# A change to a kernel

A Trainium2 kernel in raw Bass. Each change is traced through the code before it is run; then its result is given, and at the end why.

## The inputs

From the reference program:

~~~python
kernel_name = 'mk_adj_resnorm_d1_adj_r2_044b35'
_drawn_inputs = setup_inputs
def setup_inputs(seed: int=0):
    np.random.seed(seed)
    _w = jnp.asarray
    def _rec_inputs():
        import jax
        import jax.numpy as jnp
        _gk = jax.random.key(seed)
        x = -0.0005207 + 1.001 * jax.random.normal(jax.random.fold_in(_gk, 1), (4096, 128), jnp.float32)
        _a = jax.random.bernoulli(jax.random.fold_in(_gk, 2), 0.00390625, (4096, 4096))
        adj = _a.astype(jnp.int32)
        return (x, adj)
    x, adj = _rec_inputs()
    def _L0_gnn_setup():
        import jax, jax.numpy as jnp
        import numpy as np
        N = 4096
        IN_F = 128
        OUT_F = 128
        ALPHA = 0.2
        NEG_INF = -1000000000000.0
        def _xavier(key, shape, gain=1.414):
            fan_in, fan_out = (shape[0], shape[1])
            bound = gain * np.sqrt(6.0 / (fan_in + fan_out))
            return jax.random.uniform(key, shape, jnp.float32, -bound, bound)
        key = jax.random.key(seed)
        k1, k2, k3, k4 = jax.random.split(key, 4)
        inp = jax.random.normal(k1, (N, IN_F), jnp.float32)
        adj = jax.random.randint(k2, (N, N), 0, 2, jnp.int32)
        W = _xavier(k3, (IN_F, OUT_F))
        a = _xavier(k4, (2 * OUT_F, 1))
        return {'inp': inp, 'adj': adj, 'W': W, 'a': a}
    _L0_gnn_all = _L0_gnn_setup()
    _L0_gnn_in = {k: v for k, v in _L0_gnn_all.items() if k in ('W', 'a')}
    del _L0_gnn_all
    return {'x': x, 'adj': adj, 'L0_gnn_W': _L0_gnn_in['W'], 'L0_gnn_a': _L0_gnn_in['a']}
def setup_inputs(seed=0):
    import zlib
    import numpy as np
    out = dict(_drawn_inputs(seed))
    spreads = {}
    factors = {}
    for name, (base, spread) in spreads.items():
        noise = np.random.default_rng([zlib.crc32(name.encode()), seed]).standard_normal(out[name].shape)
        drawn = base * np.exp(spread * noise) if base else spread * noise
        out[name] = jnp.asarray(drawn.astype(out[name].dtype))
    for name, factor in factors.items():
        out[name] = (out[name] * factor).astype(out[name].dtype)
    return out
~~~

## The kernel

This version passes the check below.

~~~python
from contextlib import ExitStack
import numpy as np
import concourse.bass as bass
from concourse import mybir
F32 = mybir.dt.float32
BF16 = mybir.dt.bfloat16
I32 = mybir.dt.int32
ALU = mybir.AluOpType
ACT = mybir.ActivationFunctionType
AX = mybir.AxisListType
P = 128
N = 4096
TILES = 8
ROWS = TILES * P
CHUNKS = N // ROWS
STEPS = N // P
PAIR = 2
UNITS = STEPS // PAIR
ADJ_RING = 4
BODY = ADJ_RING
TURNS = UNITS // BODY
MASK_RING = 2
P_RING = 4
YW = P + 1
YS = 132
BANK = 512
SLOT = 256
ALPHA = 0.2
LIFT = 60.0
CUT = float(np.exp(np.float64(LIFT + 1.0)))
STEEP = 1.0e6
EPS = 1e-5
def gat_layer(nc, x_rows, x_cols, w_rows, w_cols, a_cols, identity, adj, out):
    with ExitStack() as ctx:
        def sb(name, shape, dt=F32):
            return ctx.enter_context(nc.sbuf_tensor(name, shape, dt))
        def sem(name):
            return ctx.enter_context(nc.semaphore(name))
        xT = sb("xT", [P, N])
        w_ext = sb("w_ext", [P, YW])
        wT = sb("wT", [P, P])
        a_sb = sb("a_sb", [P, 2])
        ident = sb("ident", [P, P])
        ones_row = sb("ones_row", [1, P])
        ones_sq = sb("ones_sq", [P, P])
        wa = sb("wa", [P, 2])
        wa1_wide = sb("wa1_wide", [P, P])
        x_sum = sb("x_sum", [P, 1])
        x_sum_wide = sb("x_sum_wide", [P, P])
        s2 = sb("s2", [P, STEPS])
        part_max = sb("part_max", [P, 1])
        top_one = sb("top_one", [1, 1])
        q_bias = sb("q_bias", [P, 1])
        f_bias = sb("f_bias", [P, 1])
        q = sb("q", [P, STEPS])
        f = sb("f", [P, STEPS])
        r = sb("r", [P, N])
        h_sum = sb("h_sum", [P, P])
        y = sb("y", [P, STEPS * YS])
        adj_ring = sb("adj_ring", [P, ADJ_RING, PAIR, ROWS], I32)
        mask_ring = sb("mask_ring", [P, MASK_RING, PAIR, ROWS], BF16)
        p_ring = sb("p_ring", [P, P_RING, ROWS])
        x_sb = sb("x_sb", [P, 2, ROWS])
        empty = sb("empty", [P, TILES])
        total = sb("total", [P, TILES])
        scale = sb("scale", [P, TILES])
        num = sb("num", [P, ROWS])
        exp_h = sb("exp_h", [P, ROWS])
        relu_h = sb("relu_h", [P, ROWS])
        elu_h = sb("elu_h", [P, ROWS])
        resid = sb("resid", [P, ROWS])
        stats = sb("stats", [P, TILES, 6])
        moments = sb("moments", [P, TILES, 2])
        eps_col = sb("eps_col", [P, 1])
        sigm_bias = sb("sigm_bias", [P, 1])
        std = sb("std", [P, TILES])
        rstd = sb("rstd", [P, TILES])
        res = sb("res", [P, 2, ROWS])
        ps = ctx.enter_context(nc.psum_tensor("ps", [P, 8 * BANK], F32))
        def acc(chunk):
            half = (chunk % 2) * 4 * BANK
            return ps[:, half:half + 4 * BANK].rearrange("p (n c) -> p n c", c=SLOT)
        y3 = y[:, :].rearrange("p (t c) -> p t c", c=YS)
        SPARE = 4 * BANK + YW + 3
        wa_ps = ps[:, SPARE:SPARE + 2]
        s2_ps = ps[:, SPARE + SLOT:SPARE + SLOT + STEPS]
        max_ps = ps[0:1, 0:P]
        top_ps = ps[:, BANK:BANK + 1]
        hsum_ps = ps[:, 2 * BANK:2 * BANK + P]
        w_landed = sem("w_landed")
        xT_landed = [sem(f"xT_landed{c}") for c in range(CHUNKS)]
        adj_landed = [sem(f"adj_landed{s}") for s in range(ADJ_RING)]
        x_landed = [sem("x_landed0"), sem("x_landed1")]
        stored = [sem("stored0"), sem("stored1")]
        consts_set = sem("consts_set")
        wa_summed = sem("wa_summed")
        wa_copied = sem("wa_copied")
        wa_spread = sem("wa_spread")
        xsum_done = sem("xsum_done")
        xsum_spread = sem("xsum_spread")
        s2_summed = sem("s2_summed")
        s2_copied = sem("s2_copied")
        part_max_done = sem("part_max_done")
        max_turned = sem("max_turned")
        top_found = sem("top_found")
        top_spread = sem("top_spread")
        bias_ready = sem("bias_ready")
        qf_ready = sem("qf_ready")
        s1_summed = sem("s1_summed")
        r_raw = sem("r_raw")
        r_ready = sem("r_ready")
        hsum_summed = sem("hsum_summed")
        hsum_copied = sem("hsum_copied")
        h_summed = sem("h_summed")
        y_ready = sem("y_ready")
        mask_ready = sem("mask_ready")
        p_ready = sem("p_ready")
        p_used = sem("p_used")
        empty_found = sem("empty_found")
        total_done = sem("total_done")
        scale_ready = sem("scale_ready")
        num_ready = sem("num_ready")
        exp_ready = sem("exp_ready")
        relu_ready = sem("relu_ready")
        elu_ready = sem("elu_ready")
        resid_ready = sem("resid_ready")
        stats_ready = sem("stats_ready")
        moments_ready = sem("moments_ready")
        std_ready = sem("std_ready")
        rstd_ready = sem("rstd_ready")
        res_ready = sem("res_ready")
        block = ctx.enter_context(nc.Block())
        @block.sync
        def _(sp):
            sp.dma_start(wT[:], w_cols).then_inc(w_landed, 16)
            sp.dma_start(a_sb[:], a_cols).then_inc(w_landed, 16)
            sp.dma_start(w_ext[:, 0:P], w_rows).then_inc(w_landed, 16)
            sp.dma_start(ident[:], identity).then_inc(w_landed, 16)
            for c in range(CHUNKS):
                sp.dma_start(xT[:, c * ROWS:(c + 1) * ROWS], x_cols[:, c * ROWS:(c + 1) * ROWS]).then_inc(xT_landed[c], 16)
            for s in range(ADJ_RING):
                sp.dma_start(adj_ring[:, s], adj[s]).then_inc(adj_landed[s], 16)
            with sp.Fori(1, CHUNKS * TURNS) as turn:
                for s in range(BODY):
                    sp.wait_ge(mask_ready, turn * BODY + (s - ADJ_RING + 1))
                    sp.dma_start(adj_ring[:, s], adj[bass.ds(turn * BODY + s, 1)].rearrange("u p k i -> p (u k) i")
                                 ).then_inc(adj_landed[s], 16)
        @block.gpsimd
        def _(pool):
            for c in range(2):
                pool.dma_start(x_sb[:, c], x_rows[c]).then_inc(x_landed[c], 16)
            for c in range(CHUNKS):
                pool.wait_ge(elu_ready, c + 1)
                pool.wait_ge(x_landed[c % 2], 16 * (c // 2 + 1))
                if c >= 1:
                    pool.wait_ge(res_ready, c)
                nc.gpsimd.tensor_tensor(resid[:], elu_h[:], x_sb[:, c % 2], ALU.add).then_inc(resid_ready, 1)
                if c + 2 < CHUNKS:
                    pool.wait_ge(resid_ready, c + 1)
                    pool.dma_start(x_sb[:, c % 2], x_rows[c + 2]).then_inc(x_landed[c % 2], 16)
                pool.wait_ge(res_ready, c + 1)
                pool.dma_start(out[c], res[:, c % 2]).then_inc(stored[c % 2], 16)
            for s in range(2):
                pool.wait_ge(stored[s], 16 * (CHUNKS // 2))
        @block.scalar
        def _(act):
            act.wait_ge(consts_set, 1)
            act.wait_ge(s2_copied, 1)
            act.wait_ge(bias_ready, 2)
            nc.scalar.activation(q[:], s2[:], ACT.Exp, bias=q_bias[:], scale=1.0 - ALPHA).then_inc(qf_ready, 1)
            nc.scalar.activation(f[:], s2[:], ACT.Exp, bias=f_bias[:], scale=ALPHA).then_inc(qf_ready, 1)
            for c in range(CHUNKS):
                act.wait_ge(s1_summed, c + 1)
                nc.scalar.activation(r[:, c * ROWS:(c + 1) * ROWS], ps[:, (c % 2) * 2 * BANK:(c % 2 + 1) * 2 * BANK], ACT.Exp,
                                     bias=q_bias[:], scale=-(1.0 - ALPHA)).then_inc(r_raw, 1)
            def mask(unit, s, landed):
                act.wait_ge(adj_landed[s], landed)
                nc.scalar.activation(mask_ring[:, s % MASK_RING], adj_ring[:, s], ACT.Sigmoid,
                                     bias=sigm_bias[:], scale=STEEP).then_inc(mask_ready, 1)
            def elu_parts(c):
                act.wait_ge(scale_ready, c + 1)
                act.wait_ge(num_ready, c + 1)
                if c >= 1:
                    act.wait_ge(elu_ready, c)
                for n in range(TILES):
                    cols = slice(n * P, (n + 1) * P)
                    e = nc.scalar.activation(exp_h[:, cols], num[:, cols], ACT.Exp, scale=scale[:, n:n + 1])
                e.then_inc(exp_ready, 1)
                for n in range(TILES):
                    cols = slice(n * P, (n + 1) * P)
                    e = nc.scalar.activation(relu_h[:, cols], num[:, cols], ACT.Relu, scale=scale[:, n:n + 1])
                e.then_inc(relu_ready, 1)
            def deviation(c):
                act.wait_ge(moments_ready, c + 1)
                nc.scalar.activation(std[:], moments[:, :, 1], ACT.Sqrt, bias=eps_col[:]).then_inc(std_ready, 1)
            for c in range(CHUNKS):
                for s in range(BODY):
                    unit = c * UNITS + s
                    if unit >= MASK_RING:
                        act.wait_ge(p_ready, PAIR * (unit - MASK_RING + 1))
                    mask(unit, s, 16 * (c * TURNS + 1))
                    if c >= 1 and s == 0:
                        elu_parts(c - 1)
                    if c >= 1 and s == 2:
                        deviation(c - 1)
                with act.Fori(c * TURNS + 1, (c + 1) * TURNS) as turn:
                    for s in range(BODY):
                        act.wait_ge(p_ready, turn * (PAIR * BODY) + PAIR * (s - MASK_RING + 1))
                        mask(None, s, turn * 16 + 16)
            elu_parts(CHUNKS - 1)
            deviation(CHUNKS - 1)
        @block.vector
        def _(dve):
            nc.vector.memset(ones_row[:], 1.0)
            nc.vector.memset(ones_sq[:], 1.0)
            nc.vector.memset(sigm_bias[:], -0.5 * STEEP)
            nc.vector.memset(eps_col[:], EPS).then_inc(consts_set, 1)
            dve.wait_ge(wa_summed, 1)
            nc.vector.tensor_copy(wa[:], wa_ps).then_inc(wa_copied, 1)
            dve.wait_ge(wa_copied, 1)
            dve.wait_ge(consts_set, 1)
            nc.vector.tensor_scalar(wa1_wide[:], ones_sq[:], wa[:, 0:1], None, ALU.mult).then_inc(wa_spread, 1)
            dve.wait_ge(w_landed, 64)
            nc.vector.tensor_copy(w_ext[:, P:YW], wa[:, 1:2]).then_inc(wa_spread, 1)
            for c in range(CHUNKS):
                dve.wait_ge(xT_landed[c], 16)
            nc.vector.reduce_sum(x_sum[:], xT[:], AX.X).then_inc(xsum_done, 1)
            dve.wait_ge(xsum_done, 1)
            nc.vector.tensor_scalar(x_sum_wide[:], ones_sq[:], x_sum[:, 0:1], None, ALU.mult).then_inc(xsum_spread, 1)
            dve.wait_ge(s2_summed, 1)
            nc.vector.reduce_max(part_max[:], s2_ps, AX.X).then_inc(part_max_done, 1)
            nc.vector.tensor_copy(s2[:], s2_ps).then_inc(s2_copied, 1)
            dve.wait_ge(max_turned, 1)
            nc.vector.reduce_max(top_one[:], max_ps, AX.X).then_inc(top_found, 1)
            dve.wait_ge(top_spread, 1)
            nc.vector.tensor_scalar(q_bias[:], top_ps, -(1.0 - ALPHA), LIFT, ALU.mult, ALU.add).then_inc(bias_ready, 1)
            nc.vector.tensor_scalar(f_bias[:], top_ps, -ALPHA, None, ALU.mult).then_inc(bias_ready, 1)
            dve.wait_ge(hsum_summed, 1)
            nc.vector.tensor_copy(h_sum[:], hsum_ps).then_inc(hsum_copied, 1)
            def cut_r(c):
                cols = r[:, c * ROWS:(c + 1) * ROWS]
                dve.wait_ge(r_raw, c + 1)
                nc.vector.tensor_scalar(cols, cols, CUT, None, ALU.min).then_inc(r_ready, 1)
            def make_y(c):
                t = slice(c * TILES, (c + 1) * TILES)
                dve.wait_ge(h_summed, c + 1)
                dve.wait_ge(qf_ready, 2)
                nc.vector.tensor_tensor(y3[:, t, 0:P], acc(1)[:, :, 0:P],
                                        f[:, t].unsqueeze(2).broadcast_to([P, TILES, P]), ALU.mult).then_inc(y_ready, 1)
                nc.vector.tensor_copy(y3[:, t, P], f[:, t]).then_inc(y_ready, 1)
            cut_r(0)
            make_y(0)
            def weigh(rows, k, q_col):
                slot = k % P_RING
                m = mask_ring[:, (k // PAIR) % MASK_RING, k % PAIR]
                nc.vector.scalar_tensor_tensor(p_ring[:, slot], rows, q_col, m, ALU.max, ALU.mult).then_inc(p_ready, 1)
            def totals(c):
                a = acc(c)
                dve.wait_ge(p_used, (c + 1) * STEPS)
                nc.vector.tensor_scalar(empty[:], a[:, :, P], 0.0, None, ALU.is_equal).then_inc(empty_found, 1)
                dve.wait_ge(empty_found, c + 1)
                nc.vector.scalar_tensor_tensor(total[:], empty[:], float(N), a[:, :, P], ALU.mult, ALU.add).then_inc(total_done, 1)
                dve.wait_ge(total_done, c + 1)
                nc.vector.reciprocal(scale[:], total[:]).then_inc(scale_ready, 1)
                dve.wait_ge(hsum_copied, 1)
                if c >= 1:
                    dve.wait_ge(relu_ready, c)
                for n in range(TILES):
                    u = nc.vector.scalar_tensor_tensor(num[:, n * P:(n + 1) * P], h_sum[:], empty[:, n:n + 1], a[:, n, 0:P],
                                                       ALU.mult, ALU.add)
                u.then_inc(num_ready, 1)
            def elu(c):
                dve.wait_ge(exp_ready, c + 1)
                dve.wait_ge(relu_ready, c + 1)
                if c >= 1:
                    dve.wait_ge(resid_ready, c)
                nc.vector.scalar_tensor_tensor(elu_h[:], exp_h[:], 1.0, relu_h[:], ALU.min, ALU.add).then_inc(elu_ready, 1)
            def row_moments(c):
                dve.wait_ge(resid_ready, c + 1)
                for n in range(TILES):
                    u = nc.vector.bn_stats(stats[:, n], resid[:, n * P:(n + 1) * P])
                u.then_inc(stats_ready, 1)
                dve.wait_ge(stats_ready, c + 1)
                for n in range(TILES):
                    u = nc.vector.bn_aggr(moments[:, n], stats[:, n])
                u.then_inc(moments_ready, 1)
            def normalise(c):
                dve.wait_ge(std_ready, c + 1)
                nc.vector.reciprocal(rstd[:], std[:]).then_inc(rstd_ready, 1)
                dve.wait_ge(rstd_ready, c + 1)
                if c >= 2:
                    dve.wait_ge(stored[c % 2], 16 * (c // 2))
                for n in range(TILES):
                    cols = slice(n * P, (n + 1) * P)
                    u = nc.vector.tensor_scalar(res[:, c % 2, cols], resid[:, cols], moments[:, n, 0:1], rstd[:, n:n + 1],
                                                ALU.subtract, ALU.mult)
                u.then_inc(res_ready, 1)
            for c in range(CHUNKS):
                rows = r[:, c * ROWS:(c + 1) * ROWS]
                dve.wait_ge(r_ready, c + 1)
                for k in range(PAIR * BODY):
                    step = c * STEPS + k
                    if k % PAIR == 0:
                        dve.wait_ge(mask_ready, step // PAIR + 1)
                    if step >= P_RING:
                        dve.wait_ge(p_used, step - P_RING + 1)
                    weigh(rows, k, q[:, k:k + 1])
                    if c == 0 and k in (1, 3, 5):
                        make_y((k + 1) // 2)
                        cut_r((k + 1) // 2)
                    if c >= 1 and k == 0:
                        totals(c - 1)
                    if c >= 1 and k == 3:
                        elu(c - 1)
                    if c >= 1 and k == 4:
                        row_moments(c - 1)
                    if c >= 1 and k == 7:
                        normalise(c - 1)
                with dve.Fori(1, TURNS) as turn:
                    for k in range(PAIR * BODY):
                        if k % PAIR == 0:
                            dve.wait_ge(mask_ready, turn * BODY + (c * UNITS + k // PAIR + 1))
                        dve.wait_ge(p_used, turn * (PAIR * BODY) + (c * STEPS + k - P_RING + 1))
                        weigh(rows, k, q[:, bass.ds(turn * (PAIR * BODY) + k, 1)])
            c = CHUNKS - 1
            totals(c)
            elu(c)
            row_moments(c)
            normalise(c)
        @block.tensor
        def _(pe):
            pe.wait_ge(w_landed, 64)
            nc.tensor.matmul(wa_ps, wT[:], a_sb[:], start=True, stop=True).then_inc(wa_summed, 1)
            pe.wait_ge(wa_copied, 1)
            for t in range(STEPS):
                if t % TILES == 0:
                    pe.wait_ge(xT_landed[t // TILES], 16)
                m = nc.tensor.matmul(s2_ps[:, t:t + 1], xT[:, t * P:(t + 1) * P], wa[:, 1:2], start=True, stop=True)
            m.then_inc(s2_summed, 1)
            pe.wait_ge(part_max_done, 1)
            nc.tensor.transpose(max_ps, part_max[:], ident[:]).then_inc(max_turned, 1)
            pe.wait_ge(xsum_spread, 1)
            nc.tensor.matmul(hsum_ps, x_sum_wide[:], w_ext[:, 0:P], start=True, stop=True).then_inc(hsum_summed, 1)
            pe.wait_ge(top_found, 1)
            nc.tensor.matmul(top_ps, ones_row[:], top_one[:], start=True, stop=True).then_inc(top_spread, 1)
            pe.wait_ge(wa_spread, 2)
            def s1_rows(c):
                for half in range(2):
                    cols = slice(c * ROWS + half * BANK, c * ROWS + (half + 1) * BANK)
                    bank = (c % 2) * 2 + half
                    m = nc.tensor.matmul(ps[:, bank * BANK:(bank + 1) * BANK], wa1_wide[:], xT[:, cols], start=True, stop=True)
                m.then_inc(s1_summed, 1)
            def h_tiles(c):
                for n in range(TILES):
                    t = c * TILES + n
                    m = nc.tensor.matmul(acc(1)[:, n, 0:P], xT[:, t * P:(t + 1) * P], w_ext[:, 0:P], start=True, stop=True)
                m.then_inc(h_summed, 1)
            pe.wait_ge(bias_ready, 2)
            pe.wait_ge(s2_copied, 1)
            s1_rows(0)
            h_tiles(0)
            pe.wait_ge(hsum_copied, 1)
            s1_rows(1)
            for c in (2, 3):
                pe.wait_ge(r_raw, c - 1)
                s1_rows(c)
            pe.wait_ge(r_raw, CHUNKS)
            def add_up(c, k, y_tile, first):
                for n in range(TILES):
                    m = nc.tensor.matmul(acc(c)[:, n, 0:YW], p_ring[:, k % P_RING, n * P:(n + 1) * P], y_tile,
                                         start=(first and n % 2 == 0), stop=True, skip_group_check=True)
                m.then_inc(p_used, 1)
            for c in range(CHUNKS):
                if c >= 2:
                    pe.wait_ge(num_ready, c - 1)
                for k in range(PAIR * BODY):
                    if c == 0 and k == 0:
                        pe.wait_ge(y_ready, 2)
                    pe.wait_ge(p_ready, c * STEPS + k + 1)
                    add_up(c, k, y3[:, k, 0:YW], k == 0)
                    if c == 0 and k in (0, 2, 4):
                        pe.wait_ge(y_ready, k + 2)
                        h_tiles(k // 2 + 1)
                if c == 0:
                    pe.wait_ge(y_ready, 2 * CHUNKS)
                with pe.Fori(1, TURNS) as turn:
                    for k in range(PAIR * BODY):
                        pe.wait_ge(p_ready, turn * (PAIR * BODY) + (c * STEPS + k + 1))
                        add_up(c, k, y[:, bass.ds(turn * (PAIR * BODY * YS) + k * YS, YW)], False)
def kernel(x, adj, L0_gnn_W, L0_gnn_a):
    import concourse.bacc as bacc
    from concourse.bass_utils import run_bass_kernel_spmd
    x, adj, W, a = (np.asarray(v) for v in (x, adj, L0_gnn_W, L0_gnn_a))
    v = adj.reshape(CHUNKS, P, TILES, CHUNKS, P, TILES // PAIR, PAIR)
    v = np.ascontiguousarray(v.transpose(0, 3, 5, 4, 6, 2, 1)).reshape(CHUNKS * UNITS, P, PAIR, ROWS)
    arrays = {
        "x_rows": x.reshape(CHUNKS, P, ROWS),
        "x_cols": np.ascontiguousarray(x.reshape(CHUNKS, P, TILES, P).transpose(3, 0, 2, 1)).reshape(P, N),
        "w_rows": W,
        "w_cols": np.ascontiguousarray(W.T),
        "a_cols": np.ascontiguousarray(a.reshape(2, P).T),
        "identity": np.eye(P, dtype=np.float32),
        "adj": v,
    }
    nc = bacc.Bacc("TRN2", target_bir_lowering=False, num_devices=1)
    aps = [nc.dram_tensor(n, list(v.shape), mybir.dt.from_np(v.dtype), kind="ExternalInput").ap() for n, v in arrays.items()]
    out = nc.dram_tensor("out", [CHUNKS, P, ROWS], F32, kind="ExternalOutput").ap()
    gat_layer(nc, *aps, out)
    result = run_bass_kernel_spmd(nc, [arrays], core_ids=[0])
    return result.results[0]["out"].reshape(N, P)
~~~

## The check

Each version is built for the chip and then run in the instruction-level simulator with its race detector on. The run must end, and the outputs must be finite and agree with the reference within bounds. A version can fail by a data race, a semaphore race, a deadlock, NaN or inf, wrong values, a read of memory that it has not written, or a refusal by the build. The simulator fills memory that was never written with NaN and refuses most reads of bytes that still belong to an earlier tile.

## Change 1, to the kernel above

~~~diff
--- before.py
+++ after.py
@@ -19,8 +19,14 @@
 ADJ_RING = 4
 BODY = ADJ_RING
 TURNS = UNITS // BODY
-MASK_RING = 2
-P_RING = 4
+MASK_RING = BODY
+P_RING = PAIR * BODY
+GROUP = 2
+GROUPS = TILES // GROUP
+GROUPED = 4
+H_AT = [0, 3, 5]
+Y_AT = [2, 5, 7]
+TOTALS_AT = 7
 YW = P + 1
 YS = 132
 BANK = 512
@@ -37,7 +43,7 @@
         def sem(name):
             return ctx.enter_context(nc.semaphore(name))
         xT = sb("xT", [P, N])
-        w_ext = sb("w_ext", [P, YW])
+        w_sb = sb("w_sb", [P, P])
         wT = sb("wT", [P, P])
         a_sb = sb("a_sb", [P, 2])
         ident = sb("ident", [P, P])
@@ -45,9 +51,9 @@
         ones_sq = sb("ones_sq", [P, P])
         wa = sb("wa", [P, 2])
         wa1_wide = sb("wa1_wide", [P, P])
-        x_sum = sb("x_sum", [P, 1])
+        halves = sb("halves", [P, N // 2])
+        table_junk = sb("table_junk", [P, 1])
         x_sum_wide = sb("x_sum_wide", [P, P])
-        s2 = sb("s2", [P, STEPS])
         part_max = sb("part_max", [P, 1])
         top_one = sb("top_one", [1, 1])
         q_bias = sb("q_bias", [P, 1])
@@ -80,26 +86,29 @@
         def acc(chunk):
             half = (chunk % 2) * 4 * BANK
             return ps[:, half:half + 4 * BANK].rearrange("p (n c) -> p n c", c=SLOT)
+        def s1_ps(chunk):
+            bank = 4 + 2 * (chunk % 2)
+            return ps[:, bank * BANK:(bank + 2) * BANK]
         y3 = y[:, :].rearrange("p (t c) -> p t c", c=YS)
-        SPARE = 4 * BANK + YW + 3
-        wa_ps = ps[:, SPARE:SPARE + 2]
-        s2_ps = ps[:, SPARE + SLOT:SPARE + SLOT + STEPS]
-        max_ps = ps[0:1, 0:P]
-        top_ps = ps[:, BANK:BANK + 1]
-        hsum_ps = ps[:, 2 * BANK:2 * BANK + P]
+        last_bank = ps[:, 7 * BANK:8 * BANK]
+        s2_ps = last_bank[:, 0:STEPS]
+        wa_ps = last_bank[:, STEPS:STEPS + 2]
+        top_ps = last_bank[:, STEPS + 2:STEPS + 3]
+        max_ps = last_bank[0:1, P:2 * P]
+        hsum_ps = acc(1)[:, 0, P:2 * P]
         w_landed = sem("w_landed")
         xT_landed = [sem(f"xT_landed{c}") for c in range(CHUNKS)]
         adj_landed = [sem(f"adj_landed{s}") for s in range(ADJ_RING)]
         x_landed = [sem("x_landed0"), sem("x_landed1")]
         stored = [sem("stored0"), sem("stored1")]
+        last_stored = sem("last_stored")
         consts_set = sem("consts_set")
         wa_summed = sem("wa_summed")
         wa_copied = sem("wa_copied")
-        wa_spread = sem("wa_spread")
+        wa1_spread = sem("wa1_spread")
         xsum_done = sem("xsum_done")
         xsum_spread = sem("xsum_spread")
         s2_summed = sem("s2_summed")
-        s2_copied = sem("s2_copied")
         part_max_done = sem("part_max_done")
         max_turned = sem("max_turned")
         top_found = sem("top_found")
@@ -113,9 +122,11 @@
         hsum_copied = sem("hsum_copied")
         h_summed = sem("h_summed")
         y_ready = sem("y_ready")
+        first_mask = sem("first_mask")
         mask_ready = sem("mask_ready")
         p_ready = sem("p_ready")
         p_used = sem("p_used")
+        last_sums = sem("last_sums")
         empty_found = sem("empty_found")
         total_done = sem("total_done")
         scale_ready = sem("scale_ready")
@@ -124,18 +135,16 @@
         relu_ready = sem("relu_ready")
         elu_ready = sem("elu_ready")
         resid_ready = sem("resid_ready")
+        last_resid = sem("last_resid")
         stats_ready = sem("stats_ready")
         moments_ready = sem("moments_ready")
         std_ready = sem("std_ready")
         rstd_ready = sem("rstd_ready")
         res_ready = sem("res_ready")
+        last_res_ready = sem("last_res_ready")
         block = ctx.enter_context(nc.Block())
         @block.sync
         def _(sp):
-            sp.dma_start(wT[:], w_cols).then_inc(w_landed, 16)
-            sp.dma_start(a_sb[:], a_cols).then_inc(w_landed, 16)
-            sp.dma_start(w_ext[:, 0:P], w_rows).then_inc(w_landed, 16)
-            sp.dma_start(ident[:], identity).then_inc(w_landed, 16)
             for c in range(CHUNKS):
                 sp.dma_start(xT[:, c * ROWS:(c + 1) * ROWS], x_cols[:, c * ROWS:(c + 1) * ROWS]).then_inc(xT_landed[c], 16)
             for s in range(ADJ_RING):
@@ -145,11 +154,30 @@
                     sp.wait_ge(mask_ready, turn * BODY + (s - ADJ_RING + 1))
                     sp.dma_start(adj_ring[:, s], adj[bass.ds(turn * BODY + s, 1)].rearrange("u p k i -> p (u k) i")
                                  ).then_inc(adj_landed[s], 16)
+            for half in range(2):
+                cols = slice(half * ROWS // 2, (half + 1) * ROWS // 2)
+                sp.wait_ge(last_res_ready, half + 1)
+                sp.dma_start(out[CHUNKS - 1][:, cols], res[:, (CHUNKS - 1) % 2, cols]).then_inc(last_stored, 16)
+            sp.wait_ge(last_stored, 32)
         @block.gpsimd
         def _(pool):
             for c in range(2):
                 pool.dma_start(x_sb[:, c], x_rows[c]).then_inc(x_landed[c], 16)
             for c in range(CHUNKS):
+                pool.wait_ge(xT_landed[c], 16)
+            width = N // 2
+            nc.gpsimd.tensor_tensor(halves[:, 0:width], xT[:, 0:width], xT[:, width:N], ALU.add).then_inc(xsum_done, 1)
+            folds = 1
+            while width > 1:
+                width //= 2
+                pool.wait_ge(xsum_done, folds)
+                nc.gpsimd.tensor_tensor(halves[:, 0:width], halves[:, 0:width], halves[:, width:2 * width], ALU.add
+                                        ).then_inc(xsum_done, 1)
+                folds += 1
+            pool.wait_ge(xsum_done, folds)
+            pool.wait_ge(consts_set, 1)
+            nc.gpsimd.tensor_scalar(x_sum_wide[:], ones_sq[:], halves[:, 0:1], None, ALU.mult).then_inc(xsum_spread, 1)
+            for c in range(CHUNKS - 1):
                 pool.wait_ge(elu_ready, c + 1)
                 pool.wait_ge(x_landed[c % 2], 16 * (c // 2 + 1))
                 if c >= 1:
@@ -160,55 +188,72 @@
                     pool.dma_start(x_sb[:, c % 2], x_rows[c + 2]).then_inc(x_landed[c % 2], 16)
                 pool.wait_ge(res_ready, c + 1)
                 pool.dma_start(out[c], res[:, c % 2]).then_inc(stored[c % 2], 16)
-            for s in range(2):
-                pool.wait_ge(stored[s], 16 * (CHUNKS // 2))
+            pool.wait_ge(stored[0], 32)
+            pool.wait_ge(stored[1], 16)
         @block.scalar
         def _(act):
+            act.dma_start(wT[:], w_cols).then_inc(w_landed, 16)
+            act.dma_start(a_sb[:], a_cols).then_inc(w_landed, 16)
+            act.dma_start(w_sb[:], w_rows).then_inc(w_landed, 16)
+            act.dma_start(ident[:], identity).then_inc(w_landed, 16)
             act.wait_ge(consts_set, 1)
-            act.wait_ge(s2_copied, 1)
+            nc.scalar.activation(table_junk[:], eps_col[:], ACT.Exp)
             act.wait_ge(bias_ready, 2)
-            nc.scalar.activation(q[:], s2[:], ACT.Exp, bias=q_bias[:], scale=1.0 - ALPHA).then_inc(qf_ready, 1)
-            nc.scalar.activation(f[:], s2[:], ACT.Exp, bias=f_bias[:], scale=ALPHA).then_inc(qf_ready, 1)
-            for c in range(CHUNKS):
+            nc.scalar.activation(q[:], s2_ps, ACT.Exp, bias=q_bias[:], scale=1.0 - ALPHA).then_inc(qf_ready, 1)
+            nc.scalar.activation(f[:], s2_ps, ACT.Exp, bias=f_bias[:], scale=ALPHA).then_inc(qf_ready, 1)
+            def make_r(c):
                 act.wait_ge(s1_summed, c + 1)
-                nc.scalar.activation(r[:, c * ROWS:(c + 1) * ROWS], ps[:, (c % 2) * 2 * BANK:(c % 2 + 1) * 2 * BANK], ACT.Exp,
+                nc.scalar.activation(r[:, c * ROWS:(c + 1) * ROWS], s1_ps(c), ACT.Exp,
                                      bias=q_bias[:], scale=-(1.0 - ALPHA)).then_inc(r_raw, 1)
-            def mask(unit, s, landed):
+            make_r(0)
+            make_r(1)
+            def mask(s, landed, count=1):
                 act.wait_ge(adj_landed[s], landed)
-                nc.scalar.activation(mask_ring[:, s % MASK_RING], adj_ring[:, s], ACT.Sigmoid,
-                                     bias=sigm_bias[:], scale=STEEP).then_inc(mask_ready, 1)
-            def elu_parts(c):
-                act.wait_ge(scale_ready, c + 1)
-                act.wait_ge(num_ready, c + 1)
-                if c >= 1:
-                    act.wait_ge(elu_ready, c)
-                for n in range(TILES):
+                nc.scalar.activation(mask_ring[:, s], adj_ring[:, s], ACT.Sigmoid,
+                                     bias=sigm_bias[:], scale=STEEP).then_inc(mask_ready, count)
+            def elu_parts(g, before, tiles):
+                act.wait_ge(scale_ready, g + 1)
+                act.wait_ge(num_ready, g + 1)
+                if before:
+                    act.wait_ge(elu_ready, before)
+                for n in tiles:
                     cols = slice(n * P, (n + 1) * P)
                     e = nc.scalar.activation(exp_h[:, cols], num[:, cols], ACT.Exp, scale=scale[:, n:n + 1])
                 e.then_inc(exp_ready, 1)
-                for n in range(TILES):
+                for n in tiles:
                     cols = slice(n * P, (n + 1) * P)
                     e = nc.scalar.activation(relu_h[:, cols], num[:, cols], ACT.Relu, scale=scale[:, n:n + 1])
                 e.then_inc(relu_ready, 1)
-            def deviation(c):
-                act.wait_ge(moments_ready, c + 1)
+            def deviation(c, groups):
+                act.wait_ge(moments_ready, groups)
                 nc.scalar.activation(std[:], moments[:, :, 1], ACT.Sqrt, bias=eps_col[:]).then_inc(std_ready, 1)
             for c in range(CHUNKS):
                 for s in range(BODY):
                     unit = c * UNITS + s
+                    if unit == 0:
+                        act.wait_ge(first_mask, 1)
+                        continue
                     if unit >= MASK_RING:
                         act.wait_ge(p_ready, PAIR * (unit - MASK_RING + 1))
-                    mask(unit, s, 16 * (c * TURNS + 1))
-                    if c >= 1 and s == 0:
-                        elu_parts(c - 1)
-                    if c >= 1 and s == 2:
-                        deviation(c - 1)
-                with act.Fori(c * TURNS + 1, (c + 1) * TURNS) as turn:
+                    mask(s, 16 * (c * TURNS + 1), 2 if unit == 1 else 1)
+                def turn_of_masks(turn):
                     for s in range(BODY):
                         act.wait_ge(p_ready, turn * (PAIR * BODY) + PAIR * (s - MASK_RING + 1))
-                        mask(None, s, turn * 16 + 16)
-            elu_parts(CHUNKS - 1)
-            deviation(CHUNKS - 1)
+                        mask(s, turn * 16 + 16)
+                if c >= 1:
+                    elu_parts(c - 1, c - 1, range(TILES))
+                    turn_of_masks(c * TURNS + 1)
+                    deviation(c - 1, c)
+                with act.Fori(c * TURNS + (2 if c >= 1 else 1), (c + 1) * TURNS) as turn:
+                    turn_of_masks(turn)
+                if c == 0:
+                    make_r(2)
+                    make_r(3)
+            nc.scalar.activation(table_junk[:], eps_col[:], ACT.Exp)
+            for g in range(GROUPS):
+                elu_parts(CHUNKS - 1 + g, CHUNKS - 1, range(g * GROUP, (g + 1) * GROUP))
+            nc.scalar.activation(table_junk[:], eps_col[:], ACT.Sqrt)
+            deviation(CHUNKS - 1, CHUNKS - 1 + GROUPS)
         @block.vector
         def _(dve):
             nc.vector.memset(ones_row[:], 1.0)
@@ -219,24 +264,16 @@
             nc.vector.tensor_copy(wa[:], wa_ps).then_inc(wa_copied, 1)
             dve.wait_ge(wa_copied, 1)
             dve.wait_ge(consts_set, 1)
-            nc.vector.tensor_scalar(wa1_wide[:], ones_sq[:], wa[:, 0:1], None, ALU.mult).then_inc(wa_spread, 1)
-            dve.wait_ge(w_landed, 64)
-            nc.vector.tensor_copy(w_ext[:, P:YW], wa[:, 1:2]).then_inc(wa_spread, 1)
-            for c in range(CHUNKS):
-                dve.wait_ge(xT_landed[c], 16)
-            nc.vector.reduce_sum(x_sum[:], xT[:], AX.X).then_inc(xsum_done, 1)
-            dve.wait_ge(xsum_done, 1)
-            nc.vector.tensor_scalar(x_sum_wide[:], ones_sq[:], x_sum[:, 0:1], None, ALU.mult).then_inc(xsum_spread, 1)
+            nc.vector.tensor_scalar(wa1_wide[:], ones_sq[:], wa[:, 0:1], None, ALU.mult).then_inc(wa1_spread, 1)
             dve.wait_ge(s2_summed, 1)
             nc.vector.reduce_max(part_max[:], s2_ps, AX.X).then_inc(part_max_done, 1)
-            nc.vector.tensor_copy(s2[:], s2_ps).then_inc(s2_copied, 1)
             dve.wait_ge(max_turned, 1)
             nc.vector.reduce_max(top_one[:], max_ps, AX.X).then_inc(top_found, 1)
             dve.wait_ge(top_spread, 1)
             nc.vector.tensor_scalar(q_bias[:], top_ps, -(1.0 - ALPHA), LIFT, ALU.mult, ALU.add).then_inc(bias_ready, 1)
             nc.vector.tensor_scalar(f_bias[:], top_ps, -ALPHA, None, ALU.mult).then_inc(bias_ready, 1)
-            dve.wait_ge(hsum_summed, 1)
-            nc.vector.tensor_copy(h_sum[:], hsum_ps).then_inc(hsum_copied, 1)
+            dve.wait_ge(adj_landed[0], 16)
+            nc.vector.tensor_scalar(mask_ring[:, 0], adj_ring[:, 0], 0.0, None, ALU.is_gt).then_inc(first_mask, 1)
             def cut_r(c):
                 cols = r[:, c * ROWS:(c + 1) * ROWS]
                 dve.wait_ge(r_raw, c + 1)
@@ -245,88 +282,123 @@
                 t = slice(c * TILES, (c + 1) * TILES)
                 dve.wait_ge(h_summed, c + 1)
                 dve.wait_ge(qf_ready, 2)
-                nc.vector.tensor_tensor(y3[:, t, 0:P], acc(1)[:, :, 0:P],
+                nc.vector.tensor_tensor(y3[:, t, 0:P], acc(min(c, 1))[:, :, 0:P],
                                         f[:, t].unsqueeze(2).broadcast_to([P, TILES, P]), ALU.mult).then_inc(y_ready, 1)
                 nc.vector.tensor_copy(y3[:, t, P], f[:, t]).then_inc(y_ready, 1)
+            make_y(0)
             cut_r(0)
-            make_y(0)
             def weigh(rows, k, q_col):
-                slot = k % P_RING
                 m = mask_ring[:, (k // PAIR) % MASK_RING, k % PAIR]
-                nc.vector.scalar_tensor_tensor(p_ring[:, slot], rows, q_col, m, ALU.max, ALU.mult).then_inc(p_ready, 1)
-            def totals(c):
+                nc.vector.scalar_tensor_tensor(p_ring[:, k % P_RING], rows, q_col, m, ALU.max, ALU.mult).then_inc(p_ready, 1)
+            def totals(c, g, before, tiles):
                 a = acc(c)
-                dve.wait_ge(p_used, (c + 1) * STEPS)
-                nc.vector.tensor_scalar(empty[:], a[:, :, P], 0.0, None, ALU.is_equal).then_inc(empty_found, 1)
-                dve.wait_ge(empty_found, c + 1)
-                nc.vector.scalar_tensor_tensor(total[:], empty[:], float(N), a[:, :, P], ALU.mult, ALU.add).then_inc(total_done, 1)
-                dve.wait_ge(total_done, c + 1)
-                nc.vector.reciprocal(scale[:], total[:]).then_inc(scale_ready, 1)
+                t = slice(tiles[0], tiles[-1] + 1)
+                nc.vector.tensor_scalar(empty[:, t], a[:, t, P], 0.0, None, ALU.is_equal).then_inc(empty_found, 1)
+                dve.wait_ge(empty_found, g + 1)
+                nc.vector.scalar_tensor_tensor(total[:, t], empty[:, t], float(N), a[:, t, P], ALU.mult, ALU.add
+                                               ).then_inc(total_done, 1)
+                dve.wait_ge(total_done, g + 1)
+                nc.vector.reciprocal(scale[:, t], total[:, t]).then_inc(scale_ready, 1)
                 dve.wait_ge(hsum_copied, 1)
-                if c >= 1:
-                    dve.wait_ge(relu_ready, c)
-                for n in range(TILES):
+                if before:
+                    dve.wait_ge(relu_ready, before)
+                for n in tiles:
                     u = nc.vector.scalar_tensor_tensor(num[:, n * P:(n + 1) * P], h_sum[:], empty[:, n:n + 1], a[:, n, 0:P],
                                                        ALU.mult, ALU.add)
                 u.then_inc(num_ready, 1)
-            def elu(c):
-                dve.wait_ge(exp_ready, c + 1)
-                dve.wait_ge(relu_ready, c + 1)
-                if c >= 1:
-                    dve.wait_ge(resid_ready, c)
-                nc.vector.scalar_tensor_tensor(elu_h[:], exp_h[:], 1.0, relu_h[:], ALU.min, ALU.add).then_inc(elu_ready, 1)
-            def row_moments(c):
-                dve.wait_ge(resid_ready, c + 1)
-                for n in range(TILES):
+            def elu(g, before, tiles):
+                cols = slice(tiles[0] * P, (tiles[-1] + 1) * P)
+                dve.wait_ge(exp_ready, g + 1)
+                dve.wait_ge(relu_ready, g + 1)
+                if before:
+                    dve.wait_ge(resid_ready, before)
+                nc.vector.scalar_tensor_tensor(elu_h[:, cols], exp_h[:, cols], 1.0, relu_h[:, cols], ALU.min, ALU.add
+                                               ).then_inc(elu_ready, 1)
+            def row_moments(g, tiles):
+                for n in tiles:
                     u = nc.vector.bn_stats(stats[:, n], resid[:, n * P:(n + 1) * P])
                 u.then_inc(stats_ready, 1)
-                dve.wait_ge(stats_ready, c + 1)
-                for n in range(TILES):
+                dve.wait_ge(stats_ready, g + 1)
+                for n in tiles:
                     u = nc.vector.bn_aggr(moments[:, n], stats[:, n])
                 u.then_inc(moments_ready, 1)
-            def normalise(c):
+            def inverse_deviation(c):
                 dve.wait_ge(std_ready, c + 1)
                 nc.vector.reciprocal(rstd[:], std[:]).then_inc(rstd_ready, 1)
                 dve.wait_ge(rstd_ready, c + 1)
-                if c >= 2:
-                    dve.wait_ge(stored[c % 2], 16 * (c // 2))
-                for n in range(TILES):
+            def normalise(c, tiles):
+                for n in tiles:
                     cols = slice(n * P, (n + 1) * P)
                     u = nc.vector.tensor_scalar(res[:, c % 2, cols], resid[:, cols], moments[:, n, 0:1], rstd[:, n:n + 1],
                                                 ALU.subtract, ALU.mult)
-                u.then_inc(res_ready, 1)
+                return u
             for c in range(CHUNKS):
                 rows = r[:, c * ROWS:(c + 1) * ROWS]
                 dve.wait_ge(r_ready, c + 1)
                 for k in range(PAIR * BODY):
                     step = c * STEPS + k
-                    if k % PAIR == 0:
+                    if step == 0:
+                        dve.wait_ge(first_mask, 1)
+                    elif step % PAIR == 0:
                         dve.wait_ge(mask_ready, step // PAIR + 1)
                     if step >= P_RING:
                         dve.wait_ge(p_used, step - P_RING + 1)
                     weigh(rows, k, q[:, k:k + 1])
-                    if c == 0 and k in (1, 3, 5):
-                        make_y((k + 1) // 2)
-                        cut_r((k + 1) // 2)
-                    if c >= 1 and k == 0:
-                        totals(c - 1)
-                    if c >= 1 and k == 3:
-                        elu(c - 1)
-                    if c >= 1 and k == 4:
-                        row_moments(c - 1)
-                    if c >= 1 and k == 7:
-                        normalise(c - 1)
-                with dve.Fori(1, TURNS) as turn:
+                    if c == 0 and k in Y_AT:
+                        make_y(Y_AT.index(k) + 1)
+                    if c == 0 and k == 7:
+                        dve.wait_ge(hsum_summed, 1)
+                        nc.vector.tensor_copy(h_sum[:], hsum_ps).then_inc(hsum_copied, 1)
+                        cut_r(1)
+                    if c >= 1 and k == TOTALS_AT:
+                        dve.wait_ge(p_used, c * STEPS)
+                        totals(c - 1, c - 1, c - 1, range(TILES))
+                def turn_of_steps(turn, between):
                     for k in range(PAIR * BODY):
                         if k % PAIR == 0:
                             dve.wait_ge(mask_ready, turn * BODY + (c * UNITS + k // PAIR + 1))
                         dve.wait_ge(p_used, turn * (PAIR * BODY) + (c * STEPS + k - P_RING + 1))
                         weigh(rows, k, q[:, bass.ds(turn * (PAIR * BODY) + k, 1)])
+                        if between:
+                            between(k)
+                def last_stages(k):
+                    if k == 1:
+                        elu(c - 1, c - 1, range(TILES))
+                    if k == 4:
+                        dve.wait_ge(resid_ready, c)
+                        row_moments(c - 1, range(TILES))
+                    if k == 6:
+                        inverse_deviation(c - 1)
+                        if c - 1 >= 2:
+                            dve.wait_ge(stored[(c - 1) % 2], 16 * ((c - 1) // 2))
+                        normalise(c - 1, range(TILES)).then_inc(res_ready, 1)
+                if c >= 1:
+                    turn_of_steps(1, last_stages)
+                with dve.Fori(2 if c >= 1 else 1, TURNS) as turn:
+                    turn_of_steps(turn, None)
+                if c == 0:
+                    cut_r(2)
+                    cut_r(3)
             c = CHUNKS - 1
-            totals(c)
-            elu(c)
-            row_moments(c)
-            normalise(c)
+            def last_moments(g):
+                tiles = range(g * GROUP, (g + 1) * GROUP)
+                cols = slice(g * GROUP * P, (g + 1) * GROUP * P)
+                elu(c + g, c, tiles)
+                dve.wait_ge(elu_ready, c + g + 1)
+                nc.vector.tensor_tensor(resid[:, cols], elu_h[:, cols], x_sb[:, c % 2, cols], ALU.add).then_inc(last_resid, 1)
+                dve.wait_ge(last_resid, g + 1)
+                row_moments(c + g, tiles)
+            dve.wait_ge(x_landed[c % 2], 32)
+            for g in range(GROUPS):
+                dve.wait_ge(last_sums, g + 1)
+                totals(c, c + g, c, range(g * GROUP, (g + 1) * GROUP))
+                if g >= 1:
+                    last_moments(g - 1)
+            last_moments(GROUPS - 1)
+            inverse_deviation(c)
+            dve.wait_ge(stored[c % 2], 16)
+            for half in range(2):
+                normalise(c, range(half * TILES // 2, (half + 1) * TILES // 2)).then_inc(last_res_ready, 1)
         @block.tensor
         def _(pe):
             pe.wait_ge(w_landed, 64)
@@ -337,56 +409,72 @@
                     pe.wait_ge(xT_landed[t // TILES], 16)
                 m = nc.tensor.matmul(s2_ps[:, t:t + 1], xT[:, t * P:(t + 1) * P], wa[:, 1:2], start=True, stop=True)
             m.then_inc(s2_summed, 1)
-            pe.wait_ge(part_max_done, 1)
-            nc.tensor.transpose(max_ps, part_max[:], ident[:]).then_inc(max_turned, 1)
-            pe.wait_ge(xsum_spread, 1)
-            nc.tensor.matmul(hsum_ps, x_sum_wide[:], w_ext[:, 0:P], start=True, stop=True).then_inc(hsum_summed, 1)
-            pe.wait_ge(top_found, 1)
-            nc.tensor.matmul(top_ps, ones_row[:], top_one[:], start=True, stop=True).then_inc(top_spread, 1)
-            pe.wait_ge(wa_spread, 2)
             def s1_rows(c):
                 for half in range(2):
                     cols = slice(c * ROWS + half * BANK, c * ROWS + (half + 1) * BANK)
-                    bank = (c % 2) * 2 + half
-                    m = nc.tensor.matmul(ps[:, bank * BANK:(bank + 1) * BANK], wa1_wide[:], xT[:, cols], start=True, stop=True)
+                    m = nc.tensor.matmul(s1_ps(c)[:, half * BANK:(half + 1) * BANK], wa1_wide[:], xT[:, cols],
+                                         start=True, stop=True)
                 m.then_inc(s1_summed, 1)
             def h_tiles(c):
                 for n in range(TILES):
                     t = c * TILES + n
-                    m = nc.tensor.matmul(acc(1)[:, n, 0:P], xT[:, t * P:(t + 1) * P], w_ext[:, 0:P], start=True, stop=True)
+                    m = nc.tensor.matmul(acc(min(c, 1))[:, n, 0:P], xT[:, t * P:(t + 1) * P], w_sb[:],
+                                         start=True, stop=True)
                 m.then_inc(h_summed, 1)
-            pe.wait_ge(bias_ready, 2)
-            pe.wait_ge(s2_copied, 1)
+            pe.wait_ge(part_max_done, 1)
+            nc.tensor.transpose(max_ps, part_max[:], ident[:]).then_inc(max_turned, 1)
+            pe.wait_ge(wa1_spread, 1)
             s1_rows(0)
+            pe.wait_ge(consts_set, 1)
+            pe.wait_ge(top_found, 1)
+            nc.tensor.matmul(top_ps, ones_row[:], top_one[:], start=True, stop=True).then_inc(top_spread, 1)
             h_tiles(0)
-            pe.wait_ge(hsum_copied, 1)
+            pe.wait_ge(qf_ready, 2)
             s1_rows(1)
-            for c in (2, 3):
-                pe.wait_ge(r_raw, c - 1)
-                s1_rows(c)
-            pe.wait_ge(r_raw, CHUNKS)
-            def add_up(c, k, y_tile, first):
-                for n in range(TILES):
+            def add_up(c, k, tiles, y_tile, first):
+                for n in tiles:
                     m = nc.tensor.matmul(acc(c)[:, n, 0:YW], p_ring[:, k % P_RING, n * P:(n + 1) * P], y_tile,
                                          start=(first and n % 2 == 0), stop=True, skip_group_check=True)
-                m.then_inc(p_used, 1)
+                return m
             for c in range(CHUNKS):
+                if c == 1:
+                    pe.wait_ge(r_raw, CHUNKS)
                 if c >= 2:
                     pe.wait_ge(num_ready, c - 1)
                 for k in range(PAIR * BODY):
                     if c == 0 and k == 0:
                         pe.wait_ge(y_ready, 2)
                     pe.wait_ge(p_ready, c * STEPS + k + 1)
-                    add_up(c, k, y3[:, k, 0:YW], k == 0)
-                    if c == 0 and k in (0, 2, 4):
-                        pe.wait_ge(y_ready, k + 2)
-                        h_tiles(k // 2 + 1)
+                    add_up(c, k, range(TILES), y3[:, k, 0:YW], k == 0).then_inc(p_used, 1)
+                    if c == 0 and k in H_AT:
+                        nodes = H_AT.index(k) + 1
+                        pe.wait_ge(r_raw, 2)
+                        pe.wait_ge(y_ready, 2 * nodes)
+                        if nodes == CHUNKS - 1:
+                            pe.wait_ge(xsum_spread, 1)
+                            nc.tensor.matmul(hsum_ps, x_sum_wide[:], w_sb[:], start=True, stop=True
+                                             ).then_inc(hsum_summed, 1)
+                        h_tiles(nodes)
                 if c == 0:
                     pe.wait_ge(y_ready, 2 * CHUNKS)
-                with pe.Fori(1, TURNS) as turn:
+                    pe.wait_ge(hsum_copied, 1)
+                    s1_rows(2)
+                    s1_rows(3)
+                turns = TURNS - 1 if c == CHUNKS - 1 else TURNS
+                with pe.Fori(1, turns) as turn:
                     for k in range(PAIR * BODY):
                         pe.wait_ge(p_ready, turn * (PAIR * BODY) + (c * STEPS + k + 1))
-                        add_up(c, k, y[:, bass.ds(turn * (PAIR * BODY * YS) + k * YS, YW)], False)
+                        add_up(c, k, range(TILES), y[:, bass.ds(turn * (PAIR * BODY * YS) + k * YS, YW)], False
+                               ).then_inc(p_used, 1)
+            c = CHUNKS - 1
+            for k in range(STEPS - PAIR * BODY, STEPS - GROUPED):
+                pe.wait_ge(p_ready, c * STEPS + k + 1)
+                add_up(c, k, range(TILES), y3[:, k, 0:YW], False).then_inc(p_used, 1)
+            pe.wait_ge(p_ready, CHUNKS * STEPS)
+            for g in range(GROUPS):
+                for k in range(STEPS - GROUPED, STEPS):
+                    m = add_up(c, k, range(g * GROUP, (g + 1) * GROUP), y3[:, k, 0:YW], False)
+                m.then_inc(last_sums, 1)
 def kernel(x, adj, L0_gnn_W, L0_gnn_a):
     import concourse.bacc as bacc
     from concourse.bass_utils import run_bass_kernel_spmd
~~~

### Trace

1. Hunks in order.
   - Constants: MASK_RING 2→4, P_RING 4→8, GROUP/GROUPED tables added.
   - Tiles: `w_ext`→`w_sb`, `x_sum`→`halves`, `table_junk` added, `s2` dropped.
   - PSUM: `s1_ps` in banks 4-7; `s2_ps`, `wa_ps`, `top_ps`, `max_ps` in bank 7; `hsum_ps` in bank 4, columns 128-255.
   - Semaphores: `first_mask`, `last_sums`, `last_resid`, `last_res_ready`, `last_stored`, `wa1_spread`.
   - SP: weight loads leave, last-chunk stores arrive.
   - Pool: fold of `xT`, three chunks only.
   - ACT: weight loads, q/f from PSUM, r spread over time, masks, grouped tail.
   - DVE: first mask, moved `make_y`/`cut_r`/`totals`, peeled turn, grouped tail.
   - PE: new prologue order, `h_tiles` at k=0,3,5, grouped last four steps.

2. Space. Large tiles in bytes per partition: xT 16384, r 16384, y 16896, adj_ring 32768, mask_ring 16384, p_ring 32768, halves 8192, x_sb 8192, res 8192, and five of 4096 (20480). These sum to 176640. Eight 512-byte tiles make 180736, and the small ones add under 1 KiB. The Trainium skill (SBUF) gives about 208 KiB usable, so this fits.

3. Bank 7 in the prologue. `wa_ps` is copied before PE passes `wa_copied`, and s2 columns 0-31 follow. DVE's `part_max` read ends before `pe.wait_ge(part_max_done, 1)` lets the transpose write. `top_ps` is written after `top_found`, so DVE's read of `max_ps` is over. Does the start flag of the top matmul destroy `s2_ps`, which ACT reads later? The Trainium skill (PSUM) says it clears bits, not data, and nothing accumulates onto s2. ACT reads s2 after `bias_ready` 2, when DVE has left the bank. `s1_rows(1)` overwrites banks 6-7 only after `pe.wait_ge(qf_ready, 2)`. Meanwhile `s1_rows(0)` uses banks 4-5 and `h_tiles(0)` banks 0-3. No collision.

4. Banks 4-7 during chunk 0. After k=0, PE waits `r_raw` 2 (both r reads finished) and `y_ready` 2, then writes h tile group 1. DVE reads it at k=2. PE at k=3 waits `y_ready` 4; DVE reads at k=5. PE at k=5 waits `y_ready` 6, writes hsum, then group 3; DVE at k=7 runs `make_y(3)`, which waits `h_summed` 4, so the hsum copy also meets an idle bank 4. hsum at columns 128-255 misses `0:P` of slot 0. Then `y_ready` 8 and `hsum_copied` 1 precede `s1_rows(2)` and `s1_rows(3)`. At c=1 `pe.wait_ge(r_raw, CHUNKS)` precedes the first acc(1) write.
   Is there a cycle? DVE k=2 needs PE k=0; DVE k=5 needs PE k=3, whose p came from DVE k=3; DVE k=7 needs PE k=5. `xsum_spread` needs only Pool's folds, the `xT` loads and `consts_set`. No cycle.

5. `acc(0)` is first used by `h_tiles(0)` with bits left set. `add_up` at k=0 waits `y_ready` 2, and its even n carries start, clearing each bank; odd n then overwrites. The later start flags land in banks 4-7 and leave acc(0) alone.

6. Pool fold. Width goes 2048 to 1: one add plus 11 folds, `folds` = 12, each with a wait on its predecessor. The output overlays in0 exactly and Pool cores keep their own partitions. `ones_sq` is read after `consts_set`. All operands are in SBUF, so they are legal for Pool.

7. Masks. Unit 0 comes from DVE into slot 0 after `adj_landed[0]` 16, and DVE waits `first_mask` before reading. ACT waits `first_mask`, then unit 1 adds 2, so `mask_ready` is 2 after unit 1 and u+1 afterwards. SP at turn 1, s=0 waits 1. Could it overwrite `adj_ring[:, 0]` under DVE's read? The value moves only after ACT passed `first_mask`, so it is ordered. Middle: turn 5, s=2 waits 19, reached when unit 18, the slot's previous user, is done. Last: turn 15, s=3 waits 60 while unit 63 is being loaded; unit 59 is finished.
   `then_inc(mask_ready, 2)`: the Trainium skill's overview says compute semaphores increment by 1. Whether the builder refuses 2 is shown by no line; this remains a residual risk.
   Slot reuse: unit 4 waits `p_ready` 2, the two steps that read slot 0. Correct.

8. p ring. Step 8 waits `p_used` 1. In chunk 3 the largest wait is turn 3, k=7: 24+103-8+1 = 120. PE gives 96+8+16+4 = 124. Steps 28-31 sit in slots 4-7, and nothing overwrites them. `pe.wait_ge(p_ready, 128)` is reachable.

9. Chunk hand-over. DVE at c=1, k=7 has met `p_used` ≥ 32 and runs totals(0). ACT has made all four masks for k 0-7 before `elu_parts` waits for it, so neither blocks the other. The next turn of ACT masks waits at most `p_ready` turn*8 = 40, already reached. Then `deviation` waits `moments_ready` from DVE k=4, and DVE k=6 waits `std_ready`; the four masks of that turn are already out. PE at c=2 waits `num_ready` 1, given in c=1; at c=3 it waits 2, given at c=2. No cycle.
   `scale` is overwritten in the next totals before its `relu_ready` wait; the preceding `elu` on DVE already waited for `relu_ready` of that chunk, closing it.

10. Final tail. Group g is tiles 2g and 2g+1, exactly bank 4+g. DVE reads it after `last_sums` g+1 while PE works on later banks. Counts: totals 4+g on `empty_found` and `total_done`; ACT waits `num_ready` 4+g; elu waits `exp_ready` 4+g; own `elu_ready` 4+g; `stats_ready` 4+g; the deviation waits 3+4 = 7. DVE issues totals(g) then last_moments(g-1), and ACT follows the same order, so no deadlock. `x_sb[:, 1]` holds chunk 3 after `x_landed[1]` 32. `resid` has been released by Pool (`resid_ready` 3) and by normalise(2) earlier on DVE, with own-engine waits in between. Result slot 1 was stored for chunk 1: `stored[1]` 16.
    SP stores each half after its own `last_res_ready`, then waits the full 32. Pool's ends are 32 and 16, matching chunks 0, 2 and chunk 1.

11. `table_junk` is written three times by ACT. Between the first two lie the mask waits; between the last two, `num_ready` for group 2 follows DVE's wait on `exp_ready` of group 0. Ordered. Its input `eps_col` is guarded by `consts_set`.

12. The DVE first mask compares int32 with an immediate and writes bf16 0/1 in SBUF. Values 0 and 1 are exact. The peeled turn uses `bass.ds` with a plain integer, giving columns 8-15 of `q`; these are in range.

13. Weighing. Every counted chain closes. The riskiest new access is the reuse of banks 4-7 by h tiles, hsum and s1, closed by `pe.wait_ge(r_raw, 2)`, the `y_ready` waits and `pe.wait_ge(hsum_copied, 1)`. What remains is the increment of 2 on a compute instruction, which no shown line refuses. The forecast is that the version passes.

Verdict before the run: it passes the check (chance of passing: 85 in 100).

### Result

The version passed the check.

## Why change 1 passed

A near version deadlocked:

~~~text
DeadlockException: Deadlock detected!
simulate(): machine quiescent with 40 timeline(s) still parked — deadlock:
  Core 0: DVE waits for ACT, ACT waits for DVE.
  The program has branches, so an instruction said to be still to come may never run.
  Core 0: DVE is stuck at I-622 (EventSemaphore, just before kernel.py:290): mask_ready (Sem135) is 19 and must be >= 20. ACT I-253 (Activation, kernel.py:212) would add 1, b
~~~

From that version to this one:

~~~diff
--- before.py
+++ after.py
@@ -237,12 +237,14 @@
                         act.wait_ge(p_ready, PAIR * (unit - MASK_RING + 1))
                     mask(s, 16 * (c * TURNS + 1), 2 if unit == 1 else 1)
-                    if c >= 1 and s == 2:
-                        elu_parts(c - 1, c - 1, range(TILES))
-                    if c >= 1 and s == 3:
-                        deviation(c - 1, c)
-                with act.Fori(c * TURNS + 1, (c + 1) * TURNS) as turn:
+                def turn_of_masks(turn):
                     for s in range(BODY):
                         act.wait_ge(p_ready, turn * (PAIR * BODY) + PAIR * (s - MASK_RING + 1))
                         mask(s, turn * 16 + 16)
+                if c >= 1:
+                    elu_parts(c - 1, c - 1, range(TILES))
+                    turn_of_masks(c * TURNS + 1)
+                    deviation(c - 1, c)
+                with act.Fori(c * TURNS + (2 if c >= 1 else 1), (c + 1) * TURNS) as turn:
+                    turn_of_masks(turn)
                 if c == 0:
                     make_r(2)
~~~

The place most likely to break is the hand-over from chunk c-1 to chunk c. DVE makes `num` only at `TOTALS_AT` = 7, after the step k=6. For c=1 that step is 38, so it waits for `mask_ready` 38//2+1 = 20, which is the mask of s=3 (unit 19).

In the near version ACT ran `elu_parts(c - 1, ...)` after the mask of s=2. There it waits for `scale_ready` 1 and `num_ready` 1, which only `totals` gives, while the mask of s=3 still lies ahead of it. The message shows `mask_ready` at 19 with 20 wanted, and ACT's activation I-253 would add 1. The exact ACT wait is cut off; by the code it is `scale_ready` 1, the first wait after the mask of s=2, since DVE at k=6 has not reached `totals`.

In the passing version `elu_parts` stands after the loop over all four s, so `mask_ready` can reach 20 and DVE gets to `totals`. The deviation likewise comes after `turn_of_masks(c * TURNS + 1)`. DVE's `inverse_deviation` at k=6 of the peeled turn therefore finds all masks of that turn already issued. Those masks need `p_ready` 40 at most, which DVE reached at k=7 before `totals`.

The rule is from the code and message: an in-order engine must not wait for a result that needs its own later instruction.

The trace in hindsight. The forecast was right. Step 9 decided it: all four masks come before `elu_parts` waits, and the next turn's masks come before `deviation` waits. The recounts agree: 180736 bytes, 12 fold increments, waits of 19 and 60 in SP, 120 against 124 for `p_used`, and 7 for the last deviation. Step 7 left open whether `then_inc(mask_ready, 2)` is accepted. The result settles that for the build and simulator. The Trainium skill's overview says compute semaphores increment by 1, and behaviour of an increment of 2 on a chip was not run.

To carry over. When work of the previous chunk is moved between the steps of two in-order engines, find which later instruction of the waiting engine the awaited result needs, and compute the semaphore value at that step, here 20 at k=6.
